# A change to a kernel

A Trainium2 kernel in raw Bass. Each change is traced through the code before it is run; then its result is given, and at the end why.

## The inputs

The reference program's inputs, by name, type and shape:

~~~text
L0_attn_x: float32 [4, 1024, 128]
L0_attn_in_proj_w: float32 [512, 128]
L0_attn_A_log: float32 [256, 16]
L0_attn_B_mat: float32 [256, 16]
L0_attn_C_mat: float32 [256, 16]
L0_attn_out_proj_w: float32 [128, 256]
L0_attn_ln_w: float32 [128]
L0_attn_ln_b: float32 [128]
L0_ffn_gate_w: float32 [128, 8]
L0_ffn_gate_b: float32 [8]
L0_ffn_w1: float32 [8, 128, 256]
L0_ffn_b1: float32 [8, 256]
L0_ffn_w2: float32 [8, 256, 128]
L0_ffn_b2: float32 [8, 128]
L1_attn_Wq: float32 [8, 128, 128]
L1_attn_Wk: float32 [8, 128, 128]
L1_attn_Wv: float32 [8, 128, 128]
L1_ffn_router_w: float32 [64, 128]
L1_ffn_correction_bias: float32 [64]
L1_ffn_up_w: float32 [64, 128, 64]
L1_ffn_down_w: float32 [64, 64, 128]
L1_ffn_shared_up_w: float32 [128, 256]
L1_ffn_shared_down_w: float32 [256, 128]
L2_attn_in_proj_w: float32 [512, 128]
L2_attn_conv_w: float32 [256, 1, 4]
L2_attn_conv_b: float32 [256]
L2_attn_x_proj_w: float32 [33, 256]
L2_attn_A_log: float32 [16]
L2_attn_D: float32 [256]
L2_attn_out_proj_w: float32 [128, 256]
L2_ffn_router_w: float32 [8, 128]
L2_ffn_W1: float32 [8, 128, 512]
L2_ffn_b1: float32 [8, 512]
L2_ffn_W2: float32 [8, 512, 128]
L2_ffn_b2: float32 [8, 128]
L3_attn_W_qkvb: float32 [3088, 128]
L3_attn_W_o: float32 [128, 1024]
L3_attn_ln_g: float32 [128]
L3_attn_ln_b: float32 [128]
L3_ffn_gate_w: float32 [128, 8]
L3_ffn_experts: float32 [8, 128, 128]
~~~

## The kernel

This version passes the check below. Parts that the changes do not touch are left out, as marked.

~~~python
import concourse.bass as bass
from concourse import mybir
from contextlib import ExitStack
F32 = mybir.dt.float32
BF16 = mybir.dt.bfloat16
U32 = mybir.dt.uint32
ALU = mybir.AluOpType
ACT = mybir.ActivationFunctionType
AX = mybir.AxisListType
P = 128
BATCH, SEQ, C = 4, 1024, 128
T = BATCH * SEQ
NT = T // P
GROUP = 512
NG = T // GROUP
TPG = GROUP // P
LN_EPS = 1e-5
LEAST = 2.0 ** -126
STAGES = ('L0', 'L1a', 'L1f', 'L2a', 'L2f', 'L3a', 'L3f')
class Chain:
    def __init__(self, eng, sem, base=0):
        self.eng, self.sem, self.base, self.n = eng, sem, base, 0
    def link(self, ins):
        self.n += 1
        ins.then_inc(self.sem, 1)
        self.eng.wait_ge(self.sem, self.base + self.n)
# ... lines 27 to 37 left out
    def sb(self, name, shape, dt=F32):
        return self.ctx.enter_context(self.nc.sbuf_tensor(f"{self.name}_{name}", shape, dt))
    def ps(self, name, shape=(P, 512), dt=F32):
        return self.ctx.enter_context(self.nc.psum_tensor(f"{self.name}_{name}", list(shape), dt))
    def sem(self, name):
        self.sems.append(self.nc.alloc_semaphore(f"{self.name}_{name}"))
        return self.sems[-1]
class Norm:
    def __init__(self, nc, s, X, XN, XT, ident, banks):
        self.nc, self.X, self.XN, self.XT, self.ident, self.banks = nc, X, XN, XT, ident, banks
        self.stats = s.sb("ln_stats", [P, NT, 6])
        self.mean, self.var, self.dev, self.rstd = (s.sb(f"ln_{n}", [P, NT]) for n in ("mean", "var", "dev", "rstd"))
        self.eps = s.sb("ln_eps", [P, 1])
        self.stats_done, self.var_ready, self.std_ready, self.rstd_ready, self.xn_ready, self.t_ready, self.xt_ready, self.chain = (s.sem(f"ln_{n}") for n in (
            "stats_done", "var_ready", "std_ready", "rstd_ready", "xn_ready", "t_ready", "xt_ready", "chain"))
    def vector(self, dve):
        v = self.nc.vector
        stats, mean, var, dev = self.stats, self.mean, self.var, self.dev
        c = Chain(dve, self.chain)
        v.memset(self.eps[:], LN_EPS).then_inc(self.stats_done, 1)
        for i in range(NT):
            v.bn_stats(stats[:, i], self.X[:, i]).then_inc(self.stats_done, 1)
        dve.wait_ge(self.stats_done, NT + 1)
        v.tensor_tensor(mean[:], stats[:, :, 1], stats[:, :, 4], ALU.add).then_inc(self.chain, 1)
        v.tensor_tensor(dev[:], stats[:, :, 1], stats[:, :, 4], ALU.subtract).then_inc(self.chain, 1)
        v.tensor_tensor(var[:], stats[:, :, 2], stats[:, :, 5], ALU.add).then_inc(self.chain, 1)
        dve.wait_ge(self.chain, 3)
        c.n = 3
        c.link(v.tensor_scalar(mean[:], mean[:], 0.5, None, ALU.mult))
        c.link(v.tensor_tensor(dev[:], dev[:], dev[:], ALU.mult))
        c.link(v.tensor_scalar(dev[:], dev[:], 0.25, None, ALU.mult))
        v.scalar_tensor_tensor(var[:], var[:], 1.0 / C, dev[:], ALU.mult, ALU.add).then_inc(self.var_ready, 1)
        dve.wait_ge(self.std_ready, 1)
        v.reciprocal(self.rstd[:], dev[:]).then_inc(self.rstd_ready, 1)
        dve.wait_ge(self.rstd_ready, 1)
        for i in range(NT):
            v.tensor_scalar(self.XN[:, i], self.X[:, i], mean[:, i:i + 1], self.rstd[:, i:i + 1], ALU.subtract, ALU.mult).then_inc(self.xn_ready, 1)
    def root(self, act):
        act.wait_ge(self.var_ready, 1)
        self.nc.scalar.activation(self.dev[:], self.var[:], ACT.Sqrt, bias=self.eps[:]).then_inc(self.std_ready, 1)
    def turn(self, pe, g):
        pe.wait_ge(self.xn_ready, (g + 1) * TPG)
        if g >= 2:
            pe.wait_ge(self.xt_ready, g - 1)
        for k in range(TPG):
            ins = self.nc.tensor.transpose(self.banks[g % 2][:, k * P:(k + 1) * P], self.XN[:, g * TPG + k], self.ident[:])
        ins.then_inc(self.t_ready, 1)
    def take(self, act, g):
        act.wait_ge(self.t_ready, g + 1)
        self.nc.scalar.activation(self.XT[:, g * GROUP:(g + 1) * GROUP], self.banks[g % 2][:], ACT.Copy).then_inc(self.xt_ready, 1)
    def wait_turned(self, eng, groups=NG):
        eng.wait_ge(self.xt_ready, groups)
def layernorm(nc, X, XN, XT, ident, name, affine=None):
    with Stage(nc, name) as s:
        stats = s.sb("stats", [P, NT, 6])
        mean, var, tmp, rstd = (s.sb(n, [P, NT]) for n in ("mean", "var", "tmp", "rstd"))
        eps = s.sb("eps", [P, 1])
# ... lines 95 to 97 left out
        stats_done, var_ready, std_ready, rstd_ready, xn_ready, t_ready, t_copied = (s.sem(n) for n in (
            "stats_done", "var_ready", "std_ready", "rstd_ready", "xn_ready", "t_ready", "t_copied"))
        ch = s.sem("vector_chain")
# ... lines 101 to 165 left out
def mixer_and_top2(nc, X, XN, XT, ident, x_dram, in_proj_w, A_log, B_mat, C_mat, out_proj_w, ln_w, ln_b, gate_w, gate_b, w1, b1, w2, b2):
    DI, DS = B_mat.shape
# ... lines 168 to 171 left out
    E, H = w1.shape[0], w1.shape[2]
    HT = H // P
    NH = E * HT
    TPB = SEQ // P
# ... lines 176 to 195 left out
    with Stage(nc, "mix") as s:
        wiT = s.sb("wiT", [P, 2 * CT * P])
        woT = s.sb("woT", [P, CT, C])
# ... lines 199 to 208 left out
        S, G = (s.sb(n, [P, NSEG, SEQ]) for n in ("S", "G"))
# ... lines 210 to 222 left out
        stats = s.sb("stats", [P, TPB, 6])
        mean, var, dev, rstd = (s.sb(n, [P, TPB]) for n in ("mean", "var", "dev", "rstd"))
        eps = s.sb("eps", [P, 1])
# ... lines 226 to 238 left out
        w_in, c_in, w_mm, w_copied, exp_ready, pj_mm, pj_used, scanned, y_ready = (s.sem(n) for n in (
            "w_in", "c_in", "w_mm", "w_copied", "exp_ready", "pj_mm", "pj_used", "scanned", "y_ready"))
        reach_ready, most_ready, out_mm, x_added, ch, fix, apart = (s.sem(n) for n in (
            "reach_ready", "most_ready", "out_mm", "x_added", "vector_chain", "fix", "apart"))
        gates_in, w1_in, w2_in, stats_done, var_ready, std_ready, xn_ready = (s.sem(n) for n in (
            "gates_in", "w1_in", "w2_in", "stats_done", "var_ready", "std_ready", "xn_ready"))
        logits_mm, shifted, ex_ready, w_ready, wt_mm, wt_copied, up_mm, relu_done, h_ready, down_mm = (s.sem(n) for n in (
            "logits_mm", "shifted", "ex_ready", "w_ready", "wt_mm", "wt_copied", "up_mm", "relu_done", "h_ready", "down_mm"))
# ... lines 247 to 252 left out
        with nc.Block() as block:
# ... lines 254 to 308 left out
                def turn(name, b, g, ready):
                    k = tr_use[name, b, g]
                    if k:
                        pe.wait_ge(tr_free, k)
                    pe.wait_ge(ready, b * TPB + (g + 1) * TPG)
                    for t in range(g * TPG, (g + 1) * TPG):
                        ins = nc.tensor.transpose(tr[:, (t % TPG) * P:(t % TPG + 1) * P], XN[:, b * TPB + t], ident[:])
                    ins.then_inc(tr_mm, 1)
# ... lines 317 to 553 left out
            def _(dve):
                c = Chain(dve, ch)
                tt, ts, stt, redu = nc.vector.tensor_tensor, nc.vector.tensor_scalar, nc.vector.scalar_tensor_tensor, nc.vector.tensor_reduce
                def correct(b, k, d):
# ... lines 558 to 561 left out
                    L = limS[:].rearrange("p k d -> p (k d)")[:, bass.ds(n, 1)]
# ... lines 563 to 576 left out
                def reaches(b):
                    dve.sem_inc(scanned, 1)
                    c.link(redu(mx[:], S[:], AX.X, ALU.max, apply_absolute_value=True))
                    for dr in range(2):
                        last = tt(reach[:, dr * CT:(dr + 1) * CT], absB[:], mx[:, dr * CT:(dr + 1) * CT].to_broadcast([P, CT, DS]), ALU.mult)
# ... lines 582 to 649 left out
                def normalise(b):
                    dve.wait_ge(std_ready, b + 1)
                    c.link(nc.vector.reciprocal(rstd[:], dev[:]))
                    for t in range(TPB):
                        i = b * TPB + t
                        ts(XN[:, i], X[:, i], mean[:, t:t + 1], rstd[:, t:t + 1], ALU.subtract, ALU.mult).then_inc(xn_ready, 1)
# ... lines 656 to 686 left out
                for d in range(DS):
                    last = nc.vector.memset(bit[:, :, d:d + 1], float(1 << d))
# ... lines 689 to 719 left out
def relu_attention(nc, X, XN, XT, ident, Wq, Wk, Wv):
    H = Wq.shape[0]
    KT = SEQ // P
# ... lines 723 to 727 left out
    with Stage(nc, "attn") as s:
# ... lines 729 to 742 left out
        w_in, w_mm, w_copied, mask_made, wqk_ready, xb_ready, q_mm, v_mm, q_dve, q_act, v_dve, v_act = (s.sem(n) for n in (
            "w_in", "w_mm", "w_copied", "mask_made", "wqk_ready", "xb_ready", "q_mm", "v_mm", "q_dve", "q_act", "v_dve", "v_act"))
        s_mm, sim_dve, sim_act, head_done, o_dve, o_act, t_mm, x_added = (s.sem(n) for n in (
            "s_mm", "sim_dve", "sim_act", "head_done", "o_dve", "o_act", "t_mm", "x_added"))
        sums_done = s.sem("sums_done")
        norm = Norm(nc, s, X, XN, XT, ident, qp)
# ... lines 749 to 751 left out
        with nc.Block() as block:
# ... lines 753 to 774 left out
            def _(pe):
                pe.wait_ge(w_in, 48)
                for h in range(H):
                    nc.tensor.matmul(sc[h // 4][:, (h % 4) * C:(h % 4 + 1) * C], wq[:, h], wk[:, h], start=True, stop=True)
                    last = nc.tensor.transpose(sc[2 + h // 4][:, (h % 4) * C:(h % 4 + 1) * C], wv[:, h], ident[:])
# ... lines 780 to 885 left out
def moe_grouped(nc, X, XN, XT, ident, router_w, bias, up_w, down_w, shared_up, shared_down):
    E, I = router_w.shape[0], up_w.shape[2]
# ... lines 888 to 901 left out
    with Stage(nc, "grp") as s:
# ... lines 903 to 913 left out
        one = s.sb("one", [P, TPG, 1])
# ... lines 915 to 922 left out
        rw_in, bias_in, w_in, made, rwT_mm, rwT_ready, logits_mm, sg_ready, c_ready, ct_mm, ct_ready = (s.sem(n) for n in (
            "rw_in", "bias_in", "w_in", "made", "rwT_mm", "rwT_ready", "logits_mm", "sg_ready", "c_ready", "ct_mm", "ct_ready"))
        up_mm, relu_done, sq_done, h_done, down_mm, o_copied, tr_mm, x_added, ch = (s.sem(n) for n in (
            "up_mm", "relu_done", "sq_done", "h_done", "down_mm", "o_copied", "tr_mm", "x_added", "vector_chain"))
        norm = Norm(nc, s, X, XN, XT, ident, (lx[1], tr[0]))
        ct_out = [s.sem(f"ct_out{g}") for g in range(NG)]
        cb_in = [s.sem(f"cb_in{k}") for k in range(CB)]
        with nc.Block() as block:
# ... lines 931 to 1063 left out
            def _(dve):
                c = Chain(dve, ch)
                tt, ts, stt, red = nc.vector.tensor_tensor, nc.vector.tensor_scalar, nc.vector.scalar_tensor_tensor, nc.vector.tensor_reduce
# ... lines 1067 to 1158 left out
def selective_scan(nc, X, XN, XT, ident, in_proj_w, conv_w, conv_b, x_proj_w, A_log, D, out_proj_w):
    DI, TAPS = conv_w.shape[0], conv_w.shape[2]
    CT = DI // P
    N = A_log.shape[0]
    PAD = TAPS - 1
    L = 64
    TPB = SEQ // P
    HALF = P // L
    CPB = SEQ // L
    CPG = GROUP // L
    ROW = 1 + 2 * N
    with Stage(nc, "ssm") as s:
# ... lines 1171 to 1176 left out
        woT = s.sb("woT", [P, CT, C])
# ... lines 1178 to 1183 left out
        after = s.sb("after", [P, P])
# ... lines 1185 to 1189 left out
        own = s.sb("own", [P, CPG, L])
# ... lines 1191 to 1202 left out
        W2 = s.sb("W2", [P, TPB, HALF, N])
# ... lines 1204 to 1210 left out
        b1 = s.sb("b1", [P, GROUP], BF16)
        q1 = s.sb("q1", [P, GROUP])
        C3 = s.sb("C3", [P, 2, GROUP], BF16)
        E = s.sb("E", [P, 2, GROUP])
# ... lines 1215 to 1223 left out
        w_in, c_in, w_mm, w_copied, wx_ready, made, padded, negA_ready = (s.sem(n) for n in (
# ... lines 1225 to 1228 left out
        C_mm, C_ready, x_mm, x_copied, suf_mm, diff_mm, diff_copied, inc_mm, ed_done, pa_done, wa_done = (s.sem(n) for n in (
# ... lines 1230 to 1232 left out
        E_ready, EB_ready, bc_mm, G_ready, sum_mm, Mt_ready, y_mm, y_ready, out_mm, x_added, ch, ach = (s.sem(n) for n in (
            "E_ready", "EB_ready", "bc_mm", "G_ready", "sum_mm", "Mt_ready", "y_mm", "y_ready", "out_mm", "x_added", "vector_chain", "scalar_chain"))
        yt_half, Hg_ready = s.sem("yt_half"), s.sem("Hg_ready")
        norm = Norm(nc, s, X, XN, XT, ident, tp)
        def by_parity(ap):
            return ap.rearrange("p (i h t) -> p h i t", h=HALF, t=L)
        with nc.Block() as block:
# ... lines 1240 to 1307 left out
            def _(pe):
# ... lines 1309 to 1311 left out
                for k in range(CT):
                    nc.tensor.transpose(pj[1][:, k * P:(k + 1) * P], wo[:, k * P:(k + 1) * P], ident[:])
                    last = nc.tensor.transpose(sm[:, k * P:k * P + ROW], wx[:, k * P:(k + 1) * P], ident[0:ROW, 0:ROW])
# ... lines 1315 to 1533 left out
            def _(dve):
                c = Chain(dve, ch)
                tt, ts, stt = nc.vector.tensor_tensor, nc.vector.tensor_scalar, nc.vector.scalar_tensor_tensor
# ... lines 1537 to 1562 left out
                def front(b):
# ... lines 1564 to 1573 left out
                    stt(C3[:, par], b1[:], low2[:], q1[:], ALU.mult, ALU.add).then_inc(C_ready, 1)
# ... lines 1575 to 1588 left out
                    tt(W2[:], wa[:].unsqueeze(2).to_broadcast([P, TPB, HALF, N]), bcast(halves[:], N), ALU.mult).then_inc(W2_ready, 1)
# ... lines 1590 to 1617 left out
                def back(b):
                    par = b % 2
                    for k in range(CT):
                        for g in range(2):
# ... lines 1622 to 1624 left out
                            stt(yt[:, k, at], xc[:, par, k, at], Ds[:, k:k + 1], tp[g][:], ALU.mult, ALU.add).then_inc(yt_half, 1)
# ... lines 1626 to 1628 left out
                    for half in range(2):
                        t0 = b * TPB + half * TPG
                        tt(X[:, t0:t0 + TPG], pj[half][:].rearrange("p (t c) -> p t c", c=C), X[:, t0:t0 + TPG], ALU.add).then_inc(x_added, 1)
# ... lines 1632 to 1642 left out
                dve.wait_ge(x_added, 2 * BATCH)
def capacity_route(nc, X, XN, XT, ident, router_w, idx, capacity, prefetch):
    E = router_w.shape[0]
    with Stage(nc, "route") as s:
# ... lines 1647 to 1652 left out
        before = s.sb("before", [P, P])
        ahead = s.sb("ahead", [P, 2, T], BF16)
        cnt = s.sb("cnt", [E, T])
        number = s.sb("number", [P, NT], mybir.dt.int32)
        own, first = s.sb("own", [P, NT, 1]), s.sb("first", [P, E])
# ... lines 1658 to 1660 left out
        ahead_ready, cnt_mm, cnt_ready, cntT_mm, ch = (s.sem(n) for n in (
            "ahead_ready", "cnt_mm", "cnt_ready", "cntT_mm", "vector_chain"))
        norm = Norm(nc, s, X, XN, XT, ident, bank[2:4])
        with nc.Block() as block:
            @block.sync
            def _(sp):
                sp.dma_start(rw[:], router_w).then_inc(rw_in, 16)
# ... lines 1668 to 1678 left out
            def _(pe):
# ... lines 1680 to 1682 left out
                def logits(g):
                    norm.wait_turned(pe, g + 1)
# ... lines 1685 to 1687 left out
                for g in range(NG):
                    norm.turn(pe, g)
# ... lines 1690 to 1710 left out
            def _(act):
                act.wait_ge(rwT_mm, 1)
                nc.scalar.activation(rwT[:], bank[0][:, 0:E], ACT.Copy).then_inc(rwT_ready, 1)
                norm.root(act)
                for g in range(NG):
                    norm.take(act, g)
                act.wait_ge(shifted, 1)
                nc.scalar.activation(ex[:], lg[:], ACT.Exp).then_inc(exp_ready, 1)
                for g in range(NG):
                    act.wait_ge(pb_mm, TPG * (g + 1))
                    nc.scalar.activation(pb[:, g * GROUP:(g + 1) * GROUP], bank[2 + g % 2][:], ACT.Copy).then_inc(pb_ready, 1)
                act.wait_ge(cnt_mm, NT)
                for k in range(NG):
                    nc.scalar.activation(cnt[:, k * GROUP:(k + 1) * GROUP], bank[k][0:E, :], ACT.Copy).then_inc(cnt_ready, 1)
                act.wait_ge(cnt_ready, NG)
            @block.vector
            def _(dve):
                c = Chain(dve, ch)
                tt, ts, stt, redu = nc.vector.tensor_tensor, nc.vector.tensor_scalar, nc.vector.scalar_tensor_tensor, nc.vector.tensor_reduce
                norm.vector(dve)
# ... lines 1731 to 1733 left out
                tt(lg[:], lg[:], red[:].to_broadcast([P, NT, E]), ALU.subtract).then_inc(shifted, 1)
                dve.wait_ge(exp_ready, 1)
                c.link(redu(red[:], ex[:], AX.X, ALU.add))
                nc.vector.reciprocal(prob[:], red[:]).then_inc(prob_ready, 1)
# ... lines 1738 to 1743 left out
                for i in range(NT):
# ... lines 1745 to 1751 left out
                    stt(ahead[:, i % 2, a:b], pb[:, a:b], p_i, before[:], ALU.subtract, ALU.is_lt).then_inc(ahead_ready, 1)
# ... lines 1753 to 1757 left out
                c.link(tt(tmp[:], hot[:], first[:].unsqueeze(1).to_broadcast([P, NT, E]), ALU.mult))
                c.link(redu(prob[:], tmp[:], AX.X, ALU.add))
                c.link(tt(red[:], red[:], prob[:], ALU.add))
                c.link(tt(tmp[:, :, 0:1], keep[:], hot[:, :, 0:1], ALU.mult))
                c.link(tt(keep[:], keep[:], tmp[:, :, 0:1], ALU.subtract))
                c.link(nc.vector.tensor_copy(own[:].rearrange("p t a -> p (t a)"), number[:]))
                c.link(tt(red[:], red[:], own[:], ALU.subtract))
# ... lines 1765 to 1779 stand in the diff
    NU, ND = len(UNITS), NG
    with Stage(nc, "cap") as s:
        w1 = s.sb("w1", [P, E, F])
# ... lines 1783 to 1789 stand in the diff
            sp.dma_start(w1[:], W1.rearrange("e c f -> c e f")).then_inc(w_in, 16)
            sp.dma_start(b1s[:], b1.rearrange("e (k p) -> p (e k)", p=P)).then_inc(w_in, 16)
            sp.dma_start(w2[:], W2.rearrange("e (k p) c -> p (e k) c", p=P)).then_inc(w_in, 16)
            sp.dma_start(b2s[:], b2.rearrange("e c -> c e")).then_inc(w_in, 16)
            sp.wait_ge(zeroed, 1)
            for e in range(1, E):
                sp.dma_start(xs_dram[(e - 1) * CAP:e * CAP].rearrange("(a p) c -> p a c", p=P), zero[:]).then_inc(cleared, 16)
# ... lines 1797 to 1799 left out
                nc.gpsimd.memset(zero[:], 0.0).then_inc(zeroed, 1)
        capacity_route(nc, X, XN, XT, ident, router_w, idx, CAP, prefetch)
        with Stage(nc, "experts") as s1:
            xe = s1.sb("xe", [P, 2, TPE, C])
            xeT = s1.sb("xeT", [P, 2, GROUP])
            h = s1.sb("h", [P, 2, KT, GROUP])
# ... lines 1806 to 1816 stand in the diff
                def _(pool):
# ... lines 1818 to 1828 stand in the diff
                        if e >= 3:
                            sp.wait_ge(x_mm, 2 * (e - 2))
                        sp.dma_start(xe[:, e % 2], xs_dram[(e - 1) * CAP:e * CAP].rearrange("(a p) c -> p a c", p=P)).then_inc(xe_in[e - 1], 16)
                    def store(U):
                        e, a, n = UNITS[U]
                        r0 = (ROWS if e == 0 else (e - 1) * CAP) + a * P
                        sp.wait_ge(yo_ready, U + 1)
                        sp.dma_start(ys_dram[r0:r0 + n * P].rearrange("(a p) c -> p a c", p=P), yo[:, U % 4, 0:n]).then_inc(stored[U % 4], 16)
                    for U in range(ND - 1):
                        store(U)
                    sp.wait_ge(sent, 16 * NT)
                    load(1)
                    load(2)
                    store(ND - 1)
                    for U in range(ND, NU):
# ... lines 1844 to 1849 stand in the diff
                        e, a, n = UNITS[U]
                        V = U - ND
                        pe.wait_ge(xe_in[e - 1], 16)
                        if V >= 2:
                            pe.wait_ge(xT_copied, V - 1)
                        for t in range(n):
                            ins = nc.tensor.transpose(xt[U % 2][:, t * P:(t + 1) * P], xe[:, e % 2, a + t], ident[:])
                        ins.then_inc(x_mm, 1)
                    def up_product(U, k):
                        e, a, n = UNITS[U]
                        if k == 0 and e:
                            pe.wait_ge(xT_copied, U - ND + 1)
                        if U * KT + k >= 2:
                            pe.wait_ge(relu_done, U * KT + k - 1)
                        x = xeT[:, U % 2, 0:n * P] if e else XT[:, a * P:(a + n) * P]
                        nc.tensor.matmul(up[k % 2][:, 0:n * P], w1[:, e, k * P:(k + 1) * P], x, start=True, stop=True).then_inc(up_mm, 1)
                    def down_product(U, k):
                        e, a, n = UNITS[U]
                        pe.wait_ge(relu_done, U * KT + k + 1)
                        if k == 0 and U >= 2:
                            pe.wait_ge(yT_ready, U - 1)
                        ins = nc.tensor.matmul(dn[U % 2][:, 0:n * P], w2[:, e * KT + k], h[:, U % 2, k, 0:n * P], start=(k == 0), stop=(k == KT - 1))
                        if k == KT - 1:
                            ins.then_inc(dn_mm, 1)
                    def turn_back(U):
                        e, a, n = UNITS[U]
                        pe.wait_ge(yT_ready, U + 1)
                        if U >= 2:
                            pe.wait_ge(yo_ready, U - 1)
                        for t in range(n):
                            ins = nc.tensor.transpose(bk[U % 2][:, t * P:(t + 1) * P], yT[:, U % 2, t * P:(t + 1) * P], ident[:])
                        ins.then_inc(bk_mm, 1)
                    pe.wait_ge(w_in, 64)
# ... lines 1883 to 1898 left out
                def _(act):
                    act.wait_ge(w_in, 64)
                    for U, (e, a, n) in enumerate(UNITS):
                        for k in range(KT):
                            act.wait_ge(up_mm, U * KT + k + 1)
                            if k == 0 and U >= 2:
                                act.wait_ge(dn_mm, U - 1)
                            nc.scalar.activation(h[:, U % 2, k, 0:n * P], up[k % 2][:, 0:n * P], ACT.Relu,
                                                 bias=b1s[:, e * KT + k:e * KT + k + 1]).then_inc(relu_done, 1)
                        act.wait_ge(dn_mm, U + 1)
                        if U >= 2:
                            act.wait_ge(bk_mm, U - 1)
                        nc.scalar.activation(yT[:, U % 2, 0:n * P], dn[U % 2][:, 0:n * P], ACT.Identity, bias=b2s[:, e:e + 1]).then_inc(yT_ready, 1)
                @block.vector
                def _(dve):
                    def take_in(U):
                        e, a, n = UNITS[U]
                        dve.wait_ge(x_mm, U - ND + 1)
                        if U - ND >= 2:
                            dve.wait_ge(up_mm, (U - 1) * KT)
                        nc.vector.tensor_copy(xeT[:, U % 2, 0:n * P], xt[U % 2][:, 0:n * P]).then_inc(xT_copied, 1)
                    def take_out(U):
                        e, a, n = UNITS[U]
                        dve.wait_ge(bk_mm, U + 1)
                        if U >= 4:
                            dve.wait_ge(stored[U % 4], 16 * (U // 4))
                        nc.vector.tensor_copy(yo[:, U % 4, 0:n].rearrange("p t c -> p (t c)"), bk[U % 2][:, 0:n * P]).then_inc(yo_ready, 1)
                    for U in range(NU):
                        if U == ND:
                            take_in(U)
                        if U:
                            take_out(U - 1)
# ... lines 1931 to 1942 stand in the diff
    JT = SEQ // P
    HD = NH * D_
    EPS = 1e-5
    SCALE = 1.0 / D_ ** 0.5
    UNIT_ROW = (0, 8, 13, 7)
    GROUPS, where = [], {}
# ... lines 1949 to 1957 left out
    NORM = 16
    ROWS = NORM + 2 * S
    NCH = HD // P
    SHIFTS = 3
    Q32 = P // 4
    with Stage(nc, "delta") as s:
        wE = s.sb("wE", [P, 2, NCH, SHIFTS, P])
        wv = s.sb("wv", [P, HD])
        wb2 = s.sb("wb2", [P, 2, Q32])
        sel = s.sb("sel", [P, NCH, 2, Q32])
        dots = s.sb("dots", [P, ROWS, P])
        h_dram = nc.dram_tensor("delta_h", [P, NT, C], F32).ap()
        h_out, h_in, sel_made = s.sem("h_out"), s.sem("h_in"), s.sem("sel_made")
        woT = s.sb("woT", [P, NCH, C])
        with Stage(nc, "wload") as s1:
            wn = s1.sb("wn", [P, 3, NCH, C])
# ... lines 1974 to 1981 stand in the diff
                def _(sp):
                    for part in range(3):
                        for h2 in range(2):
                            src = rows[:, part * D_:(part + 1) * D_, :].rearrange("(a g) o m -> g o a m", g=2)[h2]
# ... lines 1986 to 1996 stand in the diff
                        half = sel[h2 * D_:(h2 + 1) * D_]
                        nc.gpsimd.affine_select(out=half, in_=half, compare_op=ALU.not_equal, fill=1.0, base=-h2,
# ... lines 1999 to 2022 stand in the diff
                                continue
                            src = pw[part * 2 + half][:].rearrange("p (a h d) -> p a h d", h=2, d=D_)
                            for sh in range(SHIFTS):
                                dst = wE[:, part, half * 4:(half + 1) * 4, sh].rearrange("p a (h d) -> p a h d", h=2)
                                if sh:
# ... lines 2028 to 2045 stand in the diff
            NI = 2 * NCH
            NF = 2 * S
            XB = 5
            SLOTS = 5
            OWN = SLOTS - 2
            PIECES = (((0, 1, 4),), ((0, 5, 3), (3, 7, 1)), ((1, 3, 4),), ((1, 7, 1), (2, 5, 3)))
# ... lines 2052 to 2084 left out
            with nc.Block() as block:
# ... lines 2086 to 2100 left out
                def _(pe):
                    def feature(n):
                        I, k = divmod(n, NF)
                        par, a = divmod(I, NCH)
# ... lines 2105 to 2112 left out
                    def unit(w):
                        I, pos = divmod(w, NU)
                        par, a = divmod(I, NCH)
# ... lines 2116 to 2121 left out
                        for jj in range(JJ):
                            ins = nc.tensor.matmul(sums[b_][jj * Q32:(jj + 1) * Q32, :], sel[:, a, g_], slot[w % SLOTS][:, :, jj * P:(jj + 1) * P],
                                                   start=(a == 0 and pos == mates[0]), stop=(a == NCH - 1 and pos == mates[-1]))
                        ins.then_inc(unit_mm, 1)
                    pe.wait_ge(sel_made, 3)
# ... lines 2127 to 2132 left out
                def _(act):
# ... lines 2134 to 2156 left out
                    def sums_out(par):
                        act.wait_ge(unit_mm, (par + 1) * NCH * NU)
                        if par:
                            act.wait_ge(moved, 16 * 4 * JJ)
                        for k in range(3):
                            nc.scalar.activation(ev[:, k], sums[k][:], ACT.Copy).then_inc(ev_ready, 1)
# ... lines 2163 to 2182 left out
                def _(dve):
                    tt, stt = nc.vector.tensor_tensor, nc.vector.scalar_tensor_tensor
# ... lines 2185 to 2215 left out
        with Stage(nc, "alg") as s1:
            W1 = P
# ... lines 2218 to 2226 left out
            b_mm, b_ready, ch, alpha_ready, alpha_mm = (s1.sem(n) for n in ("b_mm", "b_ready", "vector_chain", "alpha_ready", "alpha_mm"))
            with nc.Block() as block:
# ... lines 2229 to 2232 left out
                def _(pe):
                    for par in range(2):
                        for jj in range(JT // 2):
                            last = nc.tensor.matmul(pb[jj * Q32:(jj + 1) * Q32, :], wb2[:, par], XTj[:, :, 2 * jj + par], start=(par == 0), stop=(par == 1))
                    last.then_inc(b_mm, 1)
                    for (t, r), i in PAIRS.items():
                        pe.wait_ge(alpha_ready, i + 1)
                        last = nc.tensor.transpose(pa[i // 4][:, (i % 4) * P:(i % 4 + 1) * P], alphaT[:, i], ident[:])
# ... lines 2241 to 2320 left out
        with Stage(nc, "out") as s1:
            v = s1.sb("v", [P, 2, S, NH, D_])
            acc = s1.sb("acc", [P, S, NH, D_])
            part = s1.sb("part", [P, S - 1, NH, D_])
# ... lines 2325 to 2328 left out
            v_mm, v_ready, acc_first, part_ready, added, acc_ready, t_mm, lT_ready, out_mm, x_done = (s1.sem(n) for n in (
# ... lines 2330 to 2332 left out
            with nc.Block() as block:
# ... lines 2334 to 2371 left out
                def _(act):
                    def take(j, t):
                        if j >= JT:
                            return
                        for half in range(2):
                            act.wait_ge(v_mm, (j * S + t) * 2 + half + 1)
                            if j >= 2:
                                act.wait_ge(acc_ready, S * (j - 1))
                            nc.scalar.activation(v[:, j % 2, t, half * 8:(half + 1) * 8].rearrange("p h d -> p (h d)"), pv[half][:], ACT.Copy).then_inc(v_ready, 1)
# ... lines 2381 to 2428 left out
    with Stage(nc, "fin") as s:
        gb = s.sb("gb", [P, 2, C])
        g_in, ch = s.sem("g_in"), s.sem("vector_chain")
# ... lines 2432 to 2443 left out
def sinkhorn_gates(nc, XT, ident, gate_w, coef):
    E = gate_w.shape[1]
    TPB = SEQ // P
    TAKEN = SEQ // E
    ITERS = 8
    ROWS = BATCH * E
    EIGHT = 8
    OB = 4
    with Stage(nc, "sink") as s:
# ... lines 2453 to 2460 left out
        own = s.sb("own", [P, P])
# ... lines 2462 to 2475 left out
        rank_mm, best_ready, consts, vp_ready, ch = (s.sem(n) for n in ("rank_mm", "best_ready", "consts", "vp_ready", "vector_chain"))
        with nc.Block() as block:
# ... lines 2478 to 2486 left out
            def _(pe):
                pe.wait_ge(gw_in, 16)
                for i in range(NT):
                    last = nc.tensor.matmul(sp_[:, i * E:(i + 1) * E], XT[:, i * P:(i + 1) * P], gw[:], start=True, stop=True)
                last.then_inc(logits_mm, 1)
# ... lines 2492 to 2501 left out
                nc.tensor.transpose(ct[:, 0:ROWS], spot_f[:], ident[0:ROWS, 0:ROWS]).then_inc(chosen_mm, 1)
# ... lines 2503 to 2510 left out
            def _(act):
                for h in range(2):
                    act.wait_ge(vt_mm, h + 1)
                    nc.scalar.activation(left[:, 0, h * GROUP:(h + 1) * GROUP], vt[h][0:ROWS, :], ACT.Copy).then_inc(left_ready, 1)
            @block.vector
            def _(dve):
                c = Chain(dve, ch)
                tt, ts, stt, redu = nc.vector.tensor_tensor, nc.vector.tensor_scalar, nc.vector.scalar_tensor_tensor, nc.vector.tensor_reduce
# ... lines 2519 to 2527 left out
                for it in range(ITERS):
                    dve.wait_ge(sums_mm, it + 1)
                    c.link(redu(col[:], sums.rearrange("p (b t e) -> p b e t", b=BATCH, e=E), AX.X, ALU.add))
                    c.link(nc.vector.reciprocal(col[:], col[:]))
# ... lines 2532 to 2534 left out
                    c.link(nc.vector.reciprocal(row[:], row[:]))
# ... lines 2536 to 2550 left out
                c.link(nc.vector.tensor_copy(chosen[:], ct[:, 0:ROWS]))
                dve.wait_ge(consts, 1)
                for r in range(ROWS):
# ... lines 2554 to 2556 left out
                dve.wait_ge(rank_mm, ROWS)
                rank = rk[:, 0:NT * E].rearrange("p (t e) -> p t e", e=E)
                c.link(ts(taken[:], rank, 0.5, None, ALU.is_gt))
                c.link(stt(key[:], rank, float(E), number[:].unsqueeze(1).to_broadcast([P, NT, E]), ALU.mult, ALU.add))
# ... lines 2561 to 2565 left out
def sinkhorn_experts(nc, X, XN, XT, ident, out_dram, gate_w, experts):
    E = experts.shape[0]
    EPB = GROUP // C
    SETS = 4
    with Stage(nc, "exp") as s:
        coef = s.sb("coef", [P, NT, E])
        w = s.sb("w", [P, E, C])
        part = s.sb("part", [P, 2, E * C])
        w_in = s.sem("w_in")
        sinkhorn_gates(nc, XT, ident, gate_w, coef)
        po = [[s.ps(f"po{k}{h}") for h in range(E // EPB)] for k in range(SETS)]
        out_mm, vec_added, part_ready, pool_added, ch, fold, x_out = (s.sem(n) for n in (
            "out_mm", "vec_added", "part_ready", "pool_added", "vector_chain", "fold", "x_out"))
        with nc.Block() as block:
            @block.sync
            def _(sp):
                sp.dma_start(w[:], experts.rearrange("e c f -> c e f")).then_inc(w_in, 16)
# ... lines 2583 to 2588 left out
            def _(pe):
                pe.wait_ge(w_in, 16)
# ... lines 2591 to 2601 left out
            def _(act):
                for k in range(NT // 2):
# ... lines 2604 to 2607 left out
                    for e in range(E):
                        ins = nc.scalar.activation(part[:, k % 2, e * C:(e + 1) * C], po[i % SETS][e // EPB][:, (e % EPB) * C:(e % EPB + 1) * C],
# ... lines 2610 to 2612 left out
            def _(pool):
                c = Chain(pool, fold)
                for k in range(NT // 2):
# ... lines 2616 to 2618 left out
                    while w_ >= C:
                        c.link(nc.gpsimd.tensor_tensor(part[:, k % 2, 0:w_], part[:, k % 2, 0:w_], part[:, k % 2, w_:2 * w_], ALU.add))
                        w_ //= 2
                    nc.gpsimd.tensor_tensor(X[:, i], X[:, i], part[:, k % 2, 0:C], ALU.add).then_inc(pool_added, 1)
            @block.vector
            def _(dve):
                c = Chain(dve, ch)
# ... lines 2626 to 2633 left out
                        else:
                            ins.then_inc(vec_added, 1)
                dve.wait_ge(vec_added, NT // 2)
def program(nc, in_, out):
    s = Stage(nc, "all")
    with s:
        X = s.sb("x", [P, NT, C])
# ... lines 2641 to 2647 stand in the diff
            @block.gpsimd
            def _(pool):
                nc.gpsimd.memset(ident[:], 0.0).then_inc(made, 1)
                pool.wait_ge(made, 1)
                nc.gpsimd.affine_select(out=ident[:], in_=ident[:], compare_op=ALU.not_equal, fill=1.0, base=0,
                                        pattern=[[-1, P]], channel_multiplier=1).then_inc(made, 1)
                pool.wait_ge(made, 2)
        def args(prefix, names):
            return [in_[f"{prefix}_{n}"] for n in names.split()]
        RUN = {
            'L0': lambda: mixer_and_top2(nc, X, XN, XT, ident, x_dram, *args("L0_attn", "in_proj_w A_log B_mat C_mat out_proj_w ln_w ln_b"),
                                         *args("L0_ffn", "gate_w gate_b w1 b1 w2 b2")),
# ... lines 2660 to 2667 stand in the diff
            if name == 'L3f':
                layernorm(nc, X, XN, XT, ident, f"ln{name}")
            RUN[name]()
def kernel(**inputs):
    import numpy as _np
    import concourse.bacc as _bacc
    from concourse import mybir as _mybir
# ... lines 2675 to 2677 left out
    for name, value in inputs.items():
        a = _np.ascontiguousarray(value)
        arrays[f"in_{name}_dram"] = a
        in_[name] = nc.dram_tensor(f"in_{name}_dram", a.shape, _mybir.dt.from_np(a.dtype), kind="ExternalInput").ap()
    out = nc.dram_tensor("out_dram", inputs["L0_attn_x"].shape, _mybir.dt.from_np(_np.dtype("float32")), kind="ExternalOutput").ap()
# ... lines 2683 to 2686 left out
~~~

## The check

Each version is built for the chip and then run in the instruction-level simulator with its race detector on. The run must end, and the outputs must be finite and agree with the reference within bounds. A version can fail by a data race, a semaphore race, a deadlock, NaN or inf, wrong values, a read of memory that it has not written, or a refusal by the build. The simulator fills memory that was never written with NaN and refuses most reads of bytes that still belong to an earlier tile.

## Change 1, to the kernel above

~~~diff
--- before.py
+++ after.py
@@ -1765,15 +1765,16 @@
                 c.link(tt(red[:], red[:], keep[:], ALU.mult))
                 c.link(tt(red[:], red[:], own[:], ALU.add))
                 c.link(nc.vector.tensor_copy(idx[:], red[:].rearrange("p t a -> p (t a)")))
-def moe_capacity(nc, X, XN, XT, ident, router_w, W1, b1, W2, b2):
+def capacity_rows(E):
+    CAP = -(-T * 5 // (E * 4))
+    return CAP, (E - 1) * CAP
+def moe_capacity(nc, X, XN, XT, ident, idx, ys_dram, router_w, W1, b1, W2, b2):
     E, F = W1.shape[0], W1.shape[2]
     KT = F // P
-    CAP = -(-T * 5 // (E * 4))
+    CAP, ROWS = capacity_rows(E)
     TPE = CAP // P
-    ROWS = (E - 1) * CAP
     HEAD = TPE - TPE // 2
     xs_dram = nc.dram_tensor("cap_xs", [ROWS + T, C], F32).ap()
-    ys_dram = nc.dram_tensor("cap_ys", [ROWS + T, C], F32).ap()
     UNITS = [(0, g * TPG, TPG) for g in range(NG)]
     for e in range(1, E):
         UNITS += [(e, 0, HEAD), (e, HEAD, TPE - HEAD)]
@@ -1783,7 +1784,6 @@
         w2 = s.sb("w2", [P, E * KT, C])
         b1s = s.sb("b1", [P, E * KT])
         b2s = s.sb("b2", [P, E])
-        idx = s.sb("idx", [P, NT], U32)
         zero = s.sb("zero", [P, TPE, C])
         w_in, zeroed, cleared = s.sem("w_in"), s.sem("zeroed"), s.sem("cleared")
         def prefetch(sp):
@@ -1806,11 +1806,10 @@
             yT = s1.sb("yT", [P, 2, GROUP])
             yo = s1.sb("yo", [P, 4, TPG, C])
             xt, up, dn, bk = ([s1.ps(f"{n}{k}") for k in range(2)] for n in ("xt", "up", "dn", "bk"))
-            sent, x_mm, xT_copied, up_mm, relu_done, dn_mm, yT_ready, bk_mm, yo_ready, x_added = (s1.sem(n) for n in (
-                "sent", "x_mm", "xT_copied", "up_mm", "relu_done", "dn_mm", "yT_ready", "bk_mm", "yo_ready", "x_added"))
+            sent, x_mm, xT_copied, up_mm, relu_done, dn_mm, yT_ready, bk_mm, yo_ready = (s1.sem(n) for n in (
+                "sent", "x_mm", "xT_copied", "up_mm", "relu_done", "dn_mm", "yT_ready", "bk_mm", "yo_ready"))
             xe_in = [s1.sem(f"xe_in{e}") for e in range(1, E)]
             stored = [s1.sem(f"stored{k}") for k in range(4)]
-            back_in = [s1.sem(f"back_in{g}") for g in range(NG)]
             n_stored = [sum(1 for U in range(NU) if U % 4 == k) for k in range(4)]
             with nc.Block() as block:
                 @block.gpsimd
@@ -1818,11 +1817,6 @@
                     pool.wait_ge(cleared, 16 * (E - 1))
                     for i in range(NT):
                         nc.gpsimd.indirect_dma_start(xs_dram, bass.IndirectOffsetOnAxis(ap=idx[:, i:i + 1], axis=0), XN[:, i], None).then_inc(sent, 16)
-                    pool.wait_ge(sent, 16 * NT)
-                    for k in range(4):
-                        pool.wait_ge(stored[k], 16 * n_stored[k])
-                    for i in range(NT):
-                        nc.gpsimd.indirect_dma_start(XN[:, i], None, ys_dram, bass.IndirectOffsetOnAxis(ap=idx[:, i:i + 1], axis=0)).then_inc(back_in[i // TPG], 16)
                 @block.sync
                 def _(sp):
                     def load(e):
@@ -1844,6 +1838,8 @@
                         if (U - ND) % 2 == 0 and UNITS[U][0] >= 2 and UNITS[U][0] + 1 < E:
                             load(UNITS[U][0] + 1)
                         store(U)
+                    for k in range(4):
+                        sp.wait_ge(stored[k], 16 * n_stored[k])
                 @block.tensor
                 def _(pe):
                     def turn_in(U):
@@ -1931,12 +1927,7 @@
                         if ND <= U + 1 < NU and U >= ND:
                             take_in(U + 1)
                     take_out(NU - 1)
-                    for g in range(NG):
-                        dve.wait_ge(back_in[g], 16 * TPG)
-                        xt_ = X[:, g * TPG:(g + 1) * TPG]
-                        nc.vector.tensor_tensor(xt_, XN[:, g * TPG:(g + 1) * TPG], xt_, ALU.add).then_inc(x_added, 1)
-                    dve.wait_ge(x_added, NG)
-def delta_rule(nc, X, XN, XT, ident, W_qkvb, W_o, ln_g, ln_b):
+def delta_rule(nc, X, XN, XT, ident, idx, ys_dram, W_qkvb, W_o, ln_g, ln_b):
     S = BATCH
     D_ = 64
     NH = W_o.shape[1] // D_
@@ -1974,8 +1965,13 @@
             wbn = s1.sb("wbn", [NH, C])
             wo_n = s1.sb("wo_n", [P, HD])
             pw = [s1.ps(f"pw{k}") for k in range(8)]
-            w_in, w_mm, w_copied, wb_zero = s1.sem("w_in"), s1.sem("w_mm"), s1.sem("w_copied"), s1.sem("wb_zero")
-            norm = Norm(nc, s1, X, XN, XT, ident, pw[1:3])
+            stats = s1.sb("stats", [P, NT, 6])
+            mean, var, dev, rstd = (s1.sb(n, [P, NT]) for n in ("mean", "var", "dev", "rstd"))
+            eps = s1.sb("eps", [P, 1])
+            w_in, w_mm, w_copied, wb_zero, x_added, stats_done, var_ready, std_ready, xn_ready, t_mm, xt_ready, ch = (s1.sem(n) for n in (
+                "w_in", "w_mm", "w_copied", "wb_zero", "x_added", "stats_done", "var_ready", "std_ready", "xn_ready", "t_mm", "xt_ready", "vector_chain"))
+            back_in = [s1.sem(f"back_in{g}") for g in range(NG)]
+            turned = pw[6:8]
             rows = W_qkvb.rearrange("(h o) m -> h o m", o=3 * D_ + 1)
             with nc.Block() as block:
                 @block.sync
@@ -1986,11 +1982,14 @@
                             sp.dma_start(wn[h2 * D_:(h2 + 1) * D_, part], src).then_inc(w_in, 16)
                     sp.dma_start(wbn[:], rows[:, 3 * D_, :]).then_inc(w_in, 16)
                     sp.dma_start(wo_n[:], W_o).then_inc(w_in, 16)
-                    sp.wait_ge(norm.xn_ready, NT)
+                    sp.wait_ge(xn_ready, NT)
                     sp.dma_start(h_dram, XN[:]).then_inc(h_out, 16)
                 @block.gpsimd
                 def _(pool):
-                    nc.gpsimd.memset(wb2[:], 0.0).then_inc(wb_zero, 1)
+                    for i in range(NT):
+                        nc.gpsimd.indirect_dma_start(XN[:, i], None, ys_dram, bass.IndirectOffsetOnAxis(ap=idx[:, i:i + 1], axis=0)).then_inc(back_in[i // TPG], 16)
+                        if i == TPG:
+                            nc.gpsimd.memset(wb2[:], 0.0).then_inc(wb_zero, 1)
                     nc.gpsimd.memset(sel[:], 0.0).then_inc(sel_made, 1)
                     pool.wait_ge(sel_made, 1)
                     for h2 in range(2):
@@ -1999,24 +1998,38 @@
                                                 pattern=[[-2, NCH], [-NH, 2], [1, Q32]], channel_multiplier=0).then_inc(sel_made, 1)
                 @block.tensor
                 def _(pe):
+                    def turn(g):
+                        pe.wait_ge(xn_ready, (g + 1) * TPG)
+                        if g >= 2:
+                            pe.wait_ge(xt_ready, g - 1)
+                        for k in range(TPG):
+                            ins = nc.tensor.transpose(turned[g % 2][:, k * P:(k + 1) * P], XN[:, g * TPG + k], ident[:])
+                        ins.then_inc(t_mm, 1)
                     pe.wait_ge(w_in, 128)
                     for part in range(3):
                         for a in range(NCH):
                             last = nc.tensor.transpose(pw[part * 2 + a // 4][:, (a % 4) * P:(a % 4 + 1) * P], wn[:, part, a], ident[:])
-                    nc.tensor.transpose(pw[6][:, 0:NH], wbn[:], ident[0:NH, 0:NH]).then_inc(w_mm, 1)
-                    for a in range(NCH):
-                        if a == 4:
-                            pe.wait_ge(w_copied, 8)
-                        last = nc.tensor.transpose(pw[7 if a < 4 else 0][:, (a % 4) * P:(a % 4 + 1) * P], wo_n[:, a * P:(a + 1) * P], ident[:])
-                        if a % 4 == 3:
-                            last.then_inc(w_mm, 1)
-                    for g in range(NG):
-                        norm.turn(pe, g)
+                    last.then_inc(w_mm, 1)
+                    turn(0)
+                    turn(1)
+                    for half in range(2):
+                        pe.wait_ge(w_copied, half + 1)
+                        for a in range(4):
+                            nc.tensor.transpose(pw[half][:, a * P:(a + 1) * P], wo_n[:, (half * 4 + a) * P:(half * 4 + a + 1) * P], ident[:])
+                    pe.wait_ge(w_copied, 3)
+                    nc.tensor.transpose(pw[2][:, 0:NH], wbn[:], ident[0:NH, 0:NH]).then_inc(w_mm, 1)
+                    for g in range(2, NG):
+                        turn(g)
                 @block.scalar
                 def _(act):
-                    norm.root(act)
-                    act.wait_ge(w_mm, 1)
-                    for part in range(3):
+                    def root(g):
+                        act.wait_ge(var_ready, g + 1)
+                        own = slice(g * TPG, (g + 1) * TPG)
+                        nc.scalar.activation(dev[:, own], var[:, own], ACT.Sqrt, bias=eps[:]).then_inc(std_ready, 1)
+                    def take(g):
+                        act.wait_ge(t_mm, g + 1)
+                        nc.scalar.activation(XT[:, g * GROUP:(g + 1) * GROUP], turned[g % 2][:], ACT.Copy).then_inc(xt_ready, 1)
+                    def weights(part):
                         for half in range(2):
                             if part == 2:
                                 nc.scalar.activation(wv[:, half * GROUP:(half + 1) * GROUP], pw[part * 2 + half][:], ACT.Copy).then_inc(w_copied, 1)
@@ -2028,18 +2041,57 @@
                                     nc.scalar.activation(dst[..., D_ - sh:], src[..., 0:sh], ACT.Copy, scale=-1.0)
                                 last = nc.scalar.activation(dst[..., 0:D_ - sh], src[..., sh:], ACT.Copy)
                             last.then_inc(w_copied, 1)
+                    root(0)
+                    root(1)
+                    act.wait_ge(w_mm, 1)
+                    for part in range(3):
+                        weights(part)
+                        take(part)
+                        root(part + 2)
+                    act.wait_ge(w_mm, 2)
                     act.wait_ge(wb_zero, 1)
                     for par in range(2):
-                        nc.scalar.activation(wb2[:, par, par * NH:(par + 1) * NH], pw[6][:, 0:NH], ACT.Copy).then_inc(w_copied, 1)
+                        nc.scalar.activation(wb2[:, par, par * NH:(par + 1) * NH], pw[2][:, 0:NH], ACT.Copy)
                     for half in range(2):
-                        act.wait_ge(w_mm, 2 + half)
-                        nc.scalar.activation(woT[:, half * 4:(half + 1) * 4].rearrange("p k c -> p (k c)"), pw[7 if half == 0 else 0][:], ACT.Copy).then_inc(w_copied, 1)
-                    for g in range(NG):
-                        norm.take(act, g)
-                    act.wait_ge(w_copied, 10)
+                        nc.scalar.activation(woT[:, half * 4:(half + 1) * 4].rearrange("p k c -> p (k c)"), pw[half][:], ACT.Copy)
+                    for g in range(3, NG):
+                        take(g)
+                        if g + 2 < NG:
+                            root(g + 2)
                 @block.vector
                 def _(dve):
-                    norm.vector(dve)
+                    c = Chain(dve, ch)
+                    tt, ts, stt = nc.vector.tensor_tensor, nc.vector.tensor_scalar, nc.vector.scalar_tensor_tensor
+                    def statistics(g):
+                        own = slice(g * TPG, (g + 1) * TPG)
+                        dve.wait_ge(back_in[g], 16 * TPG)
+                        tt(X[:, own], XN[:, own], X[:, own], ALU.add).then_inc(x_added, 1)
+                        dve.wait_ge(x_added, g + 1)
+                        for i in range(g * TPG, (g + 1) * TPG):
+                            nc.vector.bn_stats(stats[:, i], X[:, i]).then_inc(stats_done, 1)
+                        dve.wait_ge(stats_done, (g + 1) * TPG + 1)
+                        tt(mean[:, own], stats[:, own, 1], stats[:, own, 4], ALU.add).then_inc(ch, 1)
+                        tt(dev[:, own], stats[:, own, 1], stats[:, own, 4], ALU.subtract).then_inc(ch, 1)
+                        tt(var[:, own], stats[:, own, 2], stats[:, own, 5], ALU.add).then_inc(ch, 1)
+                        c.n += 3
+                        dve.wait_ge(ch, c.n)
+                        ts(mean[:, own], mean[:, own], 0.5, None, ALU.mult).then_inc(ch, 1)
+                        stt(dev[:, own], dev[:, own], 0.25, dev[:, own], ALU.mult, ALU.mult).then_inc(ch, 1)
+                        c.n += 2
+                        dve.wait_ge(ch, c.n)
+                        stt(var[:, own], var[:, own], 1.0 / C, dev[:, own], ALU.mult, ALU.add).then_inc(var_ready, 1)
+                    def normalise(g):
+                        own = slice(g * TPG, (g + 1) * TPG)
+                        dve.wait_ge(std_ready, g + 1)
+                        c.link(nc.vector.reciprocal(rstd[:, own], dev[:, own]))
+                        for i in range(g * TPG, (g + 1) * TPG):
+                            ts(XN[:, i], X[:, i], mean[:, i:i + 1], rstd[:, i:i + 1], ALU.subtract, ALU.mult).then_inc(xn_ready, 1)
+                    nc.vector.memset(eps[:], LN_EPS).then_inc(stats_done, 1)
+                    for g in range(NG):
+                        statistics(g)
+                        if g:
+                            normalise(g - 1)
+                    normalise(NG - 1)
         XTj = XT[:].rearrange("p (t j n) -> p t j n", t=S, j=JT)
         with Stage(nc, "dots") as s1:
             JJ = JT // 2
@@ -2641,7 +2693,9 @@
         XN = s.sb("xn", [P, NT, C])
         XT = s.sb("xt", [P, T])
         ident = s.sb("ident", [P, P])
+        idx = s.sb("idx", [P, NT], U32)
         made = s.sem("made")
+        ys_dram = nc.dram_tensor("cap_ys", [capacity_rows(in_["L2_ffn_router_w"].shape[0])[1] + T, C], F32).ap()
         x_dram = in_["L0_attn_x"].rearrange("b (t p) c -> p (b t) c", p=P)
         out_dram = out.rearrange("b (t p) c -> p (b t) c", p=P)
         with nc.Block() as block:
@@ -2660,8 +2714,8 @@
             'L1a': lambda: relu_attention(nc, X, XN, XT, ident, *args("L1_attn", "Wq Wk Wv")),
             'L1f': lambda: moe_grouped(nc, X, XN, XT, ident, *args("L1_ffn", "router_w correction_bias up_w down_w shared_up_w shared_down_w")),
             'L2a': lambda: selective_scan(nc, X, XN, XT, ident, *args("L2_attn", "in_proj_w conv_w conv_b x_proj_w A_log D out_proj_w")),
-            'L2f': lambda: moe_capacity(nc, X, XN, XT, ident, *args("L2_ffn", "router_w W1 b1 W2 b2")),
-            'L3a': lambda: delta_rule(nc, X, XN, XT, ident, *args("L3_attn", "W_qkvb W_o ln_g ln_b")),
+            'L2f': lambda: moe_capacity(nc, X, XN, XT, ident, idx, ys_dram, *args("L2_ffn", "router_w W1 b1 W2 b2")),
+            'L3a': lambda: delta_rule(nc, X, XN, XT, ident, idx, ys_dram, *args("L3_attn", "W_qkvb W_o ln_g ln_b")),
             'L3f': lambda: sinkhorn_experts(nc, X, XN, XT, ident, out_dram, *args("L3_ffn", "gate_w experts")),
         }
         for name in STAGES:
~~~

### Trace

1. Hunks in order.
- `capacity_rows(E)` now computes CAP and ROWS. `moe_capacity` takes `idx` and `ys_dram` as parameters and no longer creates them.
- In "experts", `x_added` and `back_in`, the Pool gather and the DVE residual add are gone. SP gains end waits on `stored[k]`.
- `delta_rule` takes `idx` and `ys_dram`. In "wload", `Norm` is replaced by local `stats`, `mean`, `var`, `dev`, `rstd`, `eps`, twelve semaphores and eight `back_in`. `turned = pw[6:8]`.
- Pool issues the gather into XN, with the `wb2` memset at i == 4.
- PE is reordered: weight transposes in pw[0..5], turns in pw[6..7], `wo` in pw[0] and pw[1], `wbn` in pw[2].
- ACT and DVE work by groups of four tiles.
- `program` owns `idx` and `cap_ys`, and the calls pass both.

2. Names and shapes. `capacity_rows(in_["L2_ffn_router_w"].shape[0])[1] + T` gives the row count. The key is what `args("L2_ffn", "router_w ...")` builds. `capacity_route` already takes E from `router_w.shape[0]`, so ROWS has the same meaning in both places. `idx` is written in `capacity_route` by `tensor_copy(idx[:], ...)` through the parameter, before either indirect DMA. The call order `idx, ys_dram, *args` matches both signatures. Inside `delta_rule` the local `ROWS` is a different number, but `ys_dram` arrives ready-made and does not use it. Whether an unseen line of `delta_rule` rebinds `idx` cannot be read.

3. Are all rows of `ys_dram` in place before the moved gather? SP ends with `sp.wait_ge(stored[k], 16 * n_stored[k])`. Stores run U = 0..ND-2, then ND-1, then ND..NU-1, once each on `stored[U % 4]`, so each count is exact. A full multiple of 16 per DMA means the data has landed. SP cannot leave the block before that, and Pool's gather stands in a later block. The scatter reads XN and increments `sent`; SP's `sp.wait_ge(sent, 16 * NT)` remains, so no scatter read is open when the gather overwrites XN.

4. Gather and residual. Group g has four DMAs on `back_in[g]`, and DVE waits for 16·4 = 64, the total, so partial counts cannot pass. Then `tt(X, XN, X)` increments `x_added`, and the wait for g+1 precedes `bn_stats`. XN of group g is rewritten only in `normalise(g)`, after that wait. Gathers still in flight write other tiles. Nothing else in wload writes X.

5. DVE counts. `stats_done`: memset gives 1, group 0 waits 5, group 3 waits 17, group 7 waits 33; each matches. `ch`: group 0 waits 3 then 5; group 1 waits 8 then 10; `normalise(0)` links to 11; group 2 waits 14 then 16. All increments come from DVE, and each waits for the full count issued so far. `(dev*0.25)*dev` in place equals the old square followed by 0.25. Read-after-write on `mean`, `dev`, `stats` and `rstd` has a wait each time. `eps` reaches ACT through DVE's wait at 5, then `var_ready`.

6. `dev` is shared between ACT and DVE. ACT writes `dev[:, own]` after `var_ready` g+1, which is attached to the instruction reading dev. DVE reads it after `std_ready` g+1. Slices of other groups are disjoint columns in SBUF.

7. Can the interleaving lock? DVE order: s0, s1, n0, s2, n1, s3, n2, ... s7, n6, n7. ACT: root0, root1, `w_mm` 1, weights0, take0, root2, weights1, take1, root3, weights2, take2, root4, then the small copies, take3, root5, ... take5, root7, take6, take7.
- root1 needs s1, which waits for no root.
- take0 needs turn0, that is xn_ready 4 from n0, which needs root0.
- root2 needs s2, after n0. take1 needs n1, which needs root1.
- take2 needs turn2, which needs `w_copied` 3 (weights1), `xt_ready` 1 (take0) and n2. n2 needs s3 and root2. All lie behind.
- root4 needs s4, after n2. take3 needs n3, which needs s4 and root3.
- take5 needs n5 after s6, with root5 done. root7 needs s7 after n5 and needs n6 not at all. take7 needs n7 and root7.
No cycle appears. `w_in` reaches 6·16 + 16 + 16 = 128.

8. PSUM banks. Is pw[0] free when `wo` lands there? ACT attaches one increment to the last copy of each half, so `w_copied` 1, 2, 3 mean pw[0], pw[1], pw[2] are drained. PE waits `half + 1` for each, then 3 before `wbn`. PE then writes different banks from those ACT still reads (pw[3] to pw[5]). `w_mm` 2 sits on the `wbn` transpose, and matmuls complete in program order, so it covers pw[0] and pw[1]. ACT waits 2 before reading any of the three, and nothing writes them afterwards. turn(g) for g ≥ 2 waits `xt_ready` g-1, so take(g-2) has emptied the bank.

9. `wb2`: Pool's memset at i == 4 increments `wb_zero`, and ACT waits for it. Pool waits for nothing before the memset, so it must come. The transpose of `wbn` gives 128 rows by NH columns in pw[2], and ACT may read PSUM.

10. `act.wait_ge(w_copied, 10)` is removed, and the copies to `wb2` and `woT` carry no increment. Do later stages read them unordered? Their readers are in later blocks ("alg", "out"). The block's exit code is not printed. The old version left its last `norm.take` write of XT unwaited by any wload line; a reference to `norm.xt_ready` in unseen later lines would have had to change, because `norm` is no longer defined. So the exit itself must order an engine's last instruction with the next block. ACT's queue is also strict FIFO, with `wb2` and `woT` ahead of five takes.

11. Semaphores left at exit: `back_in` is fully waited by DVE, `h_out` lives in the outer stage, and DMA increments on `w_in` are waited by PE. Final engine increments of `xt_ready` and `w_copied` fall under the same exit as in step 10. The new total for the stage, twenty, is small against 256.

12. h_dram store: `sp.wait_ge(xn_ready, NT)` waits 32, all of XN normalised, gathers included.

13. Space. `idx` costs 128 bytes per partition in all stages instead of one; wload's statistics tiles replace `Norm`'s equal ones. The total of the largest stage cannot be formed.

14. Weighing. No count, bank or buffer gives a fault. The riskiest new access is the gather from `ys_dram` in another stage, closed by `sp.wait_ge(stored[k], 16 * n_stored[k])`. Next is the unincremented `woT`/`wb2` copy, resting on the block exit. The forecast is that the version passes.

Verdict before the run: it passes the check (chance of passing: 87 in 100).

### Result

The version failed with a data race.

~~~text
RaceCondition: Serialization hazard (Pool instruction with Q7 core 4 reading SBUF partitions 64-79 then Pool instruction with Q7 core 0 reading SBUF partitions 64-79): the earlier instruction completes at semaphore $116 >= 64 and engine Pool has only waited for $116 >= 0 when the current instruction issues; two Q7 cores both reading, or both writing, the same 16 SBUF partitions at the same time can corrupt data and hang the Pool engine (seen on trn2 hardware). Make the Pool engine wait for the earlier instruction's completion before it issues the current one.
Earlier instruction:
I-16401 :  PL DMACopy out=[dt.float32@all_xn_set+384:[[4096, 128], [1, 128]]] in=[dt.float32@cap_ys_set:[[128, 8576], [1, 128]], dt.uint32@all_idx_set+3:[[32, 128], [1, 1]], R[Pool_last_index_16399]] queue=qPoolDynamic mode=Copy oob_is_err=True cce_op=AluOpType.bypass single_packet=False ant_dge_precooked=False  update:S[wload_back_in0]+=16
Current instruction:
I-16492 :  PL TensorScalarAffineSelect out=[dt.float32@delta_sel_set+32768:[[512, 64], [1, 512]]] in=[R[Pool_val_1065353216_16493], dt.float32@delta_sel_set+32768:[[512, 64], [1, 512]]] base=-1 pattern=[[-2, 8], [-16, 2], [1, 32]] channel_multiplier=0 compare_op=AluOpType.not_equal fill_value=nan  update:S[delta_sel_made]++1
~~~

## Trying a fix

The earlier instruction is the gather for i = 3: it reads idx column 3 over 128 partitions, Q7 core 4 taking 64-79, and brings back_in[0] ($116) to 64. The current one is the h2 = 1 affine_select on sel[64:128]. Cores count from its start partition, so core 0 takes 64-79. Before it Pool waits only for sel_made, which says nothing of DMA completion; its count on $116 is 0. The change's gather loop, placed ahead of the selects, set this off; gathers 4 to 31 are equally open. A repair must have Pool wait for all eight back_in semaphores, 16 * TPG each, before the selects. Waiting there, rather than running the selects first, leaves the gathers at the head. The h2 = 0 select and both memsets start at partition 0, so their cores match.

~~~diff
--- before.py
+++ after.py
@@ -1993,4 +1993,6 @@
                     nc.gpsimd.memset(sel[:], 0.0).then_inc(sel_made, 1)
                     pool.wait_ge(sel_made, 1)
+                    for g in range(NG):
+                        pool.wait_ge(back_in[g], 16 * TPG)
                     for h2 in range(2):
                         half = sel[h2 * D_:(h2 + 1) * D_]
~~~

Each back_in[g] gets four increments of 16, so 64 is its exact total and all 32 gathers are complete before either select. The gathers wait for nothing in this block, and another engine reads sel only in the later stage, so no cycle arises; no space is added. What remains is a hidden fault: the earlier scatters on sent are waited for by SP alone and rest on the block exit, as do the uncounted woT and wb2 copies. A pass is likely. Chance of passing: 88 in 100.

The patched version passed the check.

The run confirms that eight completion waits on Pool clear the report; the patched version was not run on a chip. The patch is a real cure. It gives up overlap of the gathers with both `affine_select` calls, although the one at h2 = 0 starts at partition 0 and needs no such wait. So the try's "must" says too much: the waits could stand before h2 = 1 alone. Alternatively, both calls could precede the gathers, with Pool waiting for `sel_made` 3. That the block exit orders the scatters and the uncounted copies rests on lines that are not printed; the try calls this a hidden fault, but the run reported none there.

## Why change 1 failed

Counting cores from the operand's start partition, as the message implies, decides the case. Before the change, block ends after DVE's `back_in` waits separated gathers from selects. The hazard is real on trn2. Whether this pair meets on a chip is open: the Trainium skill's TensorE page has each Q7 strictly FIFO, its GPSIMD page completion on all eight, so the `sel_made` wait may already end core 4's index read.

The trace in hindsight. No step visited Pool's neighbours. Step 1 listed the gathers and the `wb2` memset. Step 4 waited for the gathers on DVE's side only. Step 9 rightly found that Pool waits for nothing before the `wb2` memset, which starts at partition 0, but did not go on to the selects, before which Pool still holds no completion of its own gathers. Step 7's walk for locks left Pool out too. Step 14 is where the trace goes wrong: it weighed counts, banks and buffers, named the `ys_dram` gather and the uncounted copies as the main risks, and forecast a pass without comparing the cores of Pool's own instructions.

The printed code shows it: `half = sel[h2 * D_:(h2 + 1) * D_]` with D_ = 64 starts at partition 64 for h2 = 1, `idx[:, i:i + 1]` starts at 0, and no `pool.wait_ge(back_in...)` stands between them in the failing version.

Step 3 tested the ends of the old waits for data order only. The counts of step 5 hold, and the patched version leaves them as they are.

To carry over. When indirect DMAs move onto Pool next to Pool compute, compare the start partitions of their SBUF operands (the index column included), and see whether two different cores would both read, or both write, the same 16 partitions. Where they would, the later instruction, whichever of the two it is, must issue after the earlier one's full completion, for example by Pool's own wait or by a block end.
